# A change to a kernel

A Trainium2 kernel in raw Bass. Each change is traced through the code before it is run; then its result is given, and at the end why.

## The inputs

The reference program's inputs, by name, type and shape:

~~~text
x: float32 [4, 512, 512]
ctx_1024: float32 [4, 512, 256]
L0_attn_wq: float32 [512, 512]
L0_attn_wk: float32 [512, 512]
L0_attn_wv: float32 [512, 512]
L0_attn_wo: float32 [512, 512]
L0_attn_fq1_w: float32 [32, 32]
L0_attn_fq1_b: float32 [32]
L0_attn_fq2_w: float32 [32, 32]
L0_attn_fq2_b: float32 [32]
L0_attn_fk1_w: float32 [32, 32]
L0_attn_fk1_b: float32 [32]
L0_attn_fk2_w: float32 [32, 32]
L0_attn_fk2_b: float32 [32]
L0_attn_norm_w: float32 [32]
L0_xattn_in_proj_w: float32 [512, 256]
L0_xattn_conv_w: float32 [512, 1, 4]
L0_xattn_conv_b: float32 [512]
L0_xattn_x_proj_w: float32 [48, 512]
L0_xattn_dt_proj_w: float32 [512, 16]
L0_xattn_dt_proj_b: float32 [512]
L0_xattn_A_log: float32 [512, 16]
L0_xattn_D: float32 [512]
L0_ffn_gate_w: float32 [2048, 512]
L0_ffn_gate_b: float32 [2048]
L0_ffn_val_w: float32 [2048, 512]
L0_ffn_val_b: float32 [2048]
L0_ffn_out_w: float32 [512, 2048]
L0_ffn_out_b: float32 [512]
~~~

## The kernel

This version passes the check below. Parts that the changes do not touch are left out, as marked.

~~~python
from contextlib import ExitStack
import concourse.bass as bass
from concourse import mybir
fp32 = mybir.dt.float32
bf16 = mybir.dt.bfloat16
fp8 = mybir.dt.float8e4
ALU = mybir.AluOpType
ACT = mybir.ActivationFunctionType
AX = mybir.AxisListType
P = 128
BATCH, L, D = 4, 512, 512
CTX = 256
HEADS, DK = 16, 32
GROUPS = HEADS * DK // P
HPG = P // DK
TT = L // P
KT = D // P
N = 16
RANK = 16
TAPS = 4
# ... lines 21 to 24 left out
WPC = WCH // 3
SCALE = DK ** -0.5
# ... lines 27 to 30 left out
UNITS = 2 * N
TOTAL = BATCH * UNITS
W_IN, W_MISC, W_ATTN = 16 * 9, 16 * 9, 16 * 4
SETUP_V = 15
class Signal:
    def __init__(self, ctx, nc, name, per_row):
        self.sem = ctx.enter_context(nc.semaphore(name))
        self.per_row = per_row
    def at(self, b, n=None):
        return self.sem, b * self.per_row + (self.per_row if n is None else n)
class Banks:
    def __init__(self, ctx, nc, name, count, products):
        self.banks = [ctx.enter_context(nc.psum_tensor(f"{name}{k}", [P, 512], fp32)) for k in range(count)]
        self.full_sem = [ctx.enter_context(nc.semaphore(f"{name}{k}_full")) for k in range(count)]
        self.drained_sem = [ctx.enter_context(nc.semaphore(f"{name}{k}_drained")) for k in range(count)]
        self.place, self.order = {}, [key for key, _ in products]
        used, last = [0] * count, [-1] * count
        for i, (key, allowed) in enumerate(products):
            k = min(allowed, key=lambda k: last[k])
            assert key not in self.place
            self.place[key] = (k, used[k])
            used[k] += 1
            last[k] = i
        self.emitted = 0
    def begin(self, *key):
        assert self.order[self.emitted] == key, (self.order[self.emitted], key)
        self.emitted += 1
    def bank(self, *key):
        return self.banks[self.place[key][0]]
    def full(self, *key):
        return self.full_sem[self.place[key][0]]
    def drained(self, *key):
        return self.drained_sem[self.place[key][0]]
    def free_at(self, *key):
        k, r = self.place[key]
        return self.drained_sem[k], r
    def full_at(self, *key):
        k, r = self.place[key]
        return self.full_sem[k], r + 1
    def drained_at(self, *key):
        k, r = self.place[key]
        return self.drained_sem[k], r + 1
    def all_full_at(self, *keys):
        last = {}
        for key in keys:
            k, r = self.place[key]
            last[k] = max(last.get(k, -1), r)
        return [(self.full_sem[k], r + 1) for k, r in last.items()]
    def all_drained_at(self, *keys):
        last = {}
        for key in keys:
            k, r = self.place[key]
            last[k] = max(last.get(k, -1), r)
        return [(self.drained_sem[k], r + 1) for k, r in last.items()]
def quarters(half):
    return (2 * half, 2 * half + 1)
def front_products(b):
    return [(b, "xin", e) for e in range(KT)] + [(b, "xdbl")]
def attention_products(b):
    out = []
    for g in range(GROUPS):
        out += [(b, m, g) for m in ("q1", "q2", "k1", "k2")]
        if g + 1 < GROUPS:
            out += [(b, "q", g + 1)]
        if g:
            out += [(b, "ms", g - 1)]
        if b + 1 < BATCH and g == 2:
            out += [(b + 1, "dt", 0), (b + 1, "dt", 1)]
        out += [(b, "kfT", g), (b, "S", g, 0), (b, "S", g, 1), (b, "kv", g)]
        if g + 1 < GROUPS:
            out += [(b, "k", g + 1)]
        out += [(b, "o", g), (b, "S", g, 2), (b, "S", g, 3)]
        if g + 1 < GROUPS:
            out += [(b, "v", g + 1)]
        if b == 0 and g == 1:
            out += [(0, "gsum")]
    return out
def ffn_products(f, b):
    out = [(f, "rT")] + [(f, "xqT", k) for k in range(KT)]
    for t in range(TT):
        for c in range(HC):
            out += [(f, "G", t, c), (f, "V", t, c)]
            if t == TT - 1 and b is not None and b + 1 < BATCH:
                out += [(b + 1, "xin", c)]
            if t and c in (1, 2):
                out += [(f, "hT", t - 1, j) for j in quarters(c - 1)]
        if t:
# ... lines 118 to 136 stand in the diff
        out += on(every, [(f, "yT", t) for t in range(TT)])
        out += on(every, ffn_products(f, b if b < BATCH else None))
        if b < BATCH:
            out += on(every, [(b, "q", 0), (b, "k", 0)])
        out += on(every, [(f, "hT", TT - 1, j) for j in quarters(0)])
        if b + 1 < BATCH:
# ... lines 143 to 149 stand in the diff
    return out
FIRST_POINTS = [("r", i) for i in range(4)] + [("a", g, i) for g in range(GROUPS) for i in range(7)]
LATER_POINTS = ([("r", i) for i in range(8)]
                + [("f", t, i) for t in range(TT) for i in range(2 if t else 3)]
                + [("a", g, i) for g in range(GROUPS) for i in (0, 2, 4, 6)][:-1])
assert len(FIRST_POINTS) == len(LATER_POINTS) == UNITS
# ... lines 156 to 161 stand in the diff
def decoder_layer(nc, x, ctxT, wqT, wkT, wvT, woT, fmaps, fbias, normw, inT, convw, convb, xpT, dtpT, dtb, alog,
                  dskip, wffn, ffbias, outb, ident, ident16, id96, causal, headones, out, parts):
    ctx = ExitStack()
    with ctx:
        def sb(name, shape, dt=fp32):
            return ctx.enter_context(nc.sbuf_tensor(name, shape, dt))
        def signal(name, per_row):
            return Signal(ctx, nc, name, per_row)
        def once(name):
            return ctx.enter_context(nc.semaphore(name))
        WQ, WK, WV, WO = (sb(n, [P, KT, D]) for n in ("WQ", "WK", "WV", "WO"))
        FM = sb("FM", [P, 4, P])
        FB = sb("FB", [P, 4])
# ... lines 175 to 177 left out
        CW = sb("CW", [P, KT, TAPS])
        CB = sb("CB", [P, KT])
        WXP = sb("WXP", [P, KT, 2 * N + RANK])
        WDT = sb("WDT", [2 * N + RANK, D])
        DTB = sb("DTB", [P, KT])
        ACOL = sb("ACOL", [P, KT, N])
        DSK = sb("DSK", [P, KT])
        W8 = sb("W8", [P, WCH, 1024], fp8)
        BROW = sb("BROW", [P, HID], bf16)
        RP = sb("RP", [P, TT, 2, 64], bf16)
# ... lines 188 to 191 left out
        IDF = sb("IDF", [P, P])
        IDB = sb("IDB", [P, P], bf16)
        ID96 = sb("ID96", [96, 32], bf16)
        CAUSAL = sb("CAUSAL", [P, P])
        HONES = sb("HONES", [P, P])
        BIAS = sb("BIAS", [P, HID // 64])
        BREST = sb("BREST", [P, HID // 64])
        BPART = sb("BPART", [P, 3, HID // 64], bf16)
        EPSC = sb("EPSC", [P, 1])
        MAGICC = sb("MAGICC", [P, 1])
        MAGICN = sb("MAGICN", [P, 1])
        SHIFTC = sb("SHIFTC", [P, 1])
        ONEC = sb("ONEC", [P, 1])
        XBC = sb("XBC", [2 * N + RANK, L])
# ... lines 206 to 215 stand in the diff
        XNT = sb("XNT", [P, KT, L])
        OT = sb("OT", [P, KT, L])
        ARENA = sb("ARENA", [P, 6144])
        CT = X1[:, 0:CTX // P, :]
        DECAY, decay_before, turn = [], [], 0
        for u in range(TOTAL):
            point = (LATER_POINTS if u >= UNITS else FIRST_POINTS)[u % UNITS]
            if point in (("f", 1, 0), ("f", 1, 1)):
                DECAY.append(("OT", point[2]))
            else:
                DECAY.append(("DEC", turn % 4))
                turn += 1
            decay_before.append(max((m for m in range(u) if DECAY[m] == DECAY[u]), default=None))
# ... lines 229 to 237 left out
        KFN = part(3072, 512).rearrange("p (c d) -> p c d", c=TT)
        V = [part(3584 + 512 * i, 512).rearrange("p (c d) -> p c d", c=TT) for i in range(2)]
        ST = [part(4608 + 512 * i, 512) for i in range(2)]
        BCR = X1[0:32, 2, :]
        BC2 = X1[0:32, 3, 0:L // 2].bitcast(bf16)
# ... lines 243 to 245 left out
        Z = part(0, 2048).rearrange("p (t d) -> p t d", t=TT)
        KVB = part(5632, 384).rearrange("p (c d) -> p c d", c=3)
        XQT = part(1024, 1024, bf16).rearrange("p (k t) -> p k t", k=KT)
        G = [part(2048 + 512 * i, 512) for i in range(2)]
        HT = part(3072, 1024, bf16).rearrange("p (k t) -> p k t", k=HK)
# ... lines 251 to 265 left out
        RSTD = sb("RSTD", [P, TT])
        NMR = sb("NMR", [P, TT])
        AMX = sb("AMX", [P, TT])
        AMC = sb("AMC", [P, TT])
        RIN = sb("RIN", [P, TT])
        SXQ = sb("SXQ", [P, TT])
        SDQ = sb("SDQ", [P, 2, TT])
        RSC = sb("RSC", [P, TT, 2])
        RS2 = sb("RS2", [P, TT, 2])
        RS3 = sb("RS3", [P, TT, 2])
        HAM = sb("HAM", [P, 5, TT])
        SHO = sb("SHO", [P, TT])
        ABS = sb("ABS", [P, WCH])
        ASUM = sb("ASUM", [P, 3])
# ... lines 280 to 287 stand in the diff
        w_attn = once("w_attn")
        bias_parts = once("bias_parts")
        parts_stored = once("parts_stored")
        brow_loaded = once("brow_loaded")
        w_misc = once("w_misc")
        x_loaded = signal("x_loaded", 16)
        xb_loaded = signal("xb_loaded", 16)
        ctx_loaded = signal("ctx_loaded", 16)
        out_stored = signal("out_stored", 16 * TT)
        setup_v = once("setup_v")
        setup_a = once("setup_a")
        w_abs = [once(f"w_abs{i}") for i in range(len(ABS_STAGE))]
# ... lines 300 to 302 left out
        tern_done = once("tern_done")
        gam_step = once("gam_step")
        tap_done = signal("tap_done", KT)
        conv_step = signal("conv_step", KT * (TAPS - 2))
        u_ready = signal("u_ready", KT)
        split_step = signal("split_step", 5)
        bc_parts = signal("bc_parts", 1)
        dt_raw = signal("dt_raw", KT)
        ex_ready = signal("ex_ready", KT)
        series_ready = signal("series_ready", KT)
        ln_ready = signal("ln_ready", KT)
        sp_step = signal("sp_step", 3 * KT)
# ... lines 315 to 321 stand in the diff
        da_ready = signal("da_ready", UNITS)
        b_bcast = signal("b_bcast", UNITS)
        dbu_done = signal("dbu_done", UNITS)
        scan_done = signal("scan_done", UNITS)
        hc_done = signal("hc_done", UNITS)
        y_summed = signal("y_summed", UNITS)
        ln_stats = [signal(f"ln{i}_stats", 2 * TT) for i in range(3)]
        ln_log = [signal(f"ln{i}_log", 1) for i in range(3)]
        ln_rstd = [signal(f"ln{i}_rstd", 1) for i in range(3)]
        nmr_step = signal("nmr_step", 1)
        xn_ready = signal("xn_ready", TT)
        kv_step = signal("kv_step", GROUPS)
        kv_ready = signal("kv_ready", GROUPS)
# ... lines 335 to 341 stand in the diff
        rp_step = signal("rp_step", 5)
        h_step = signal("h_step", 6 * TT)
        hr_ready = signal("hr_ready", 2 * TT)
        bias_added = signal("bias_added", 1)
        block = ctx.enter_context(nc.Block())
        @block.sync
        def _(sp):
            def context(b):
                sp.dma_start(CT, ctxT[b].rearrange("(k p) t -> p k t", p=P)).then_inc(ctx_loaded.sem, 16)
            def c_row(u):
                b, _, n = unit(u)
                if u % UNITS == 0:
                    sp.wait_ge(*c_stored.at(b))
                if u >= 3:
                    sp.wait_ge(*hc_done.at(0, u - 2))
                sp.dma_start(CROW[u % 3][:, :], c_rows[b, n].partition_broadcast(P)).then_inc(c_loaded[u % 3].sem, 16)
            def store_c(b):
                sp.wait_ge(*R.drained_at(b, "xdbl"))
                sp.dma_start(c_rows[b], XBC[N:2 * N, :]).then_inc(c_stored.sem, 16)
# ... lines 361 to 381 left out
            for dst, src in ((WIN[:, :, :], inT.rearrange("(k p) n -> p k n", p=P)),
                             (CW[:, :, :], convw), (CB[:, :], convb),
                             (WXP[:, :, :], xpT.rearrange("(k p) n -> p k n", p=P)),
                             (WDT[2 * N:, :], dtpT), (DTB[:, :], dtb), (ACOL[:, :, :], alog), (DSK[:, :], dskip),
# ... lines 386 to 388 left out
            for dst, src in ((IDF[:, :], ident), (IDB[:, :], ident16), (CAUSAL[:, :], causal),
# ... lines 390 to 425 left out
            for b in range(1, BATCH):
                f = b - 1
                sp.wait_ge(*R.full_at(f, "o", GROUPS - 1))
                sp.dma_start(XB, x[b].rearrange("(t p) d -> p t d", p=P)).then_inc(xb_loaded.sem, 16)
                for j in range(UNITS):
# ... lines 431 to 440 left out
                    if b * UNITS + j + 3 < TOTAL:
# ... lines 442 to 448 left out
        def _(pe):
            def product(key, terms, ready=()):
# ... lines 451 to 453 left out
                for n, (o, lhs, rhs, start) in enumerate(terms):
                    last = pe.matmul(o, lhs, rhs, start=start, stop=n == len(terms) - 1)
                last.then_inc(R.full(*key), 1)
# ... lines 457 to 463 left out
            def xdbl(b):
                key = (b, "xdbl")
                product(key, over_k(R.bank(*key)[0:2 * N + RANK, :], [(WXP[:, k, :], U[:, k, :]) for k in range(KT)]),
                        [u_ready.at(b)])
            def step_size(b, e):
                key = (b, "dt", e)
                product(key, over_k(R.bank(*key)[:, :], [(WDT[2 * N:, e * P:(e + 1) * P], XBC[2 * N:, :])]),
                        [R.drained_at(b, "xdbl")])
            def transposes(key, source, ready):
# ... lines 473 to 476 left out
                for i in range(KT):
                    last = pe.transpose(o[:, i * P:(i + 1) * P], source(i), IDF[:, :])
                last.then_inc(R.full(*key), 1)
# ... lines 480 to 486 left out
            def v(b, g):
# ... lines 488 to 491 left out
                for t in range(TT):
                    for k in range(KT):
                        last = pe.matmul(o[:, t * P:(t + 1) * P], XNT[:, k, t * P:(t + 1) * P],
                                         WV[:, k, g * P:(g + 1) * P], start=k == 0, stop=k == KT - 1)
                last.then_inc(R.full(*key), 1)
# ... lines 497 to 502 left out
            def kv(b, g):
# ... lines 504 to 508 left out
                for c in range(TT - 1):
                    last = pe.matmul(o[:, c * P:(c + 1) * P], KFN[:, c, :], V[(g + 1) % 2][:, c, :], start=True, stop=True)
                last.then_inc(R.full(*key), 1)
            def scores(b, g, h):
# ... lines 513 to 518 left out
                for c in range(TT):
                    last = pe.matmul(o[:, c * P:(c + 1) * P], KF[rows, c * P:(c + 1) * P],
                                     QF[rows, c * P:(c + 1) * P], start=True, stop=True)
                last.then_inc(R.full(*key), 1)
            def attend(b, g, pair):
                key = (b, "o", g)
                o = R.bank(*key)
                if pair == 0:
# ... lines 527 to 529 left out
                    for c in range(1, TT):
                        pe.matmul(o[:, c * P:(c + 1) * P], KVB[:, c - 1, :], QF[:, c * P:(c + 1) * P],
                                  start=c == 1, stop=False, skip_group_check=True)
# ... lines 533 to 535 left out
                for c in range(TT):
                    for h in heads:
                        rows = slice(DK * h, DK * (h + 1))
                        last = pe.matmul(o[rows, c * P:(c + 1) * P], V[(g + 1) % 2][:, c, rows],
                                         ST[h % 2][:, c * P:(c + 1) * P], start=False, stop=True,
                                         skip_group_check=True)
                if pair:
                    last.then_inc(R.full(*key), 1)
            def mean_square(b, g):
                key = (b, "ms", g)
                product(key, over_k(R.bank(*key)[:, :], [(HONES[:, :], OT[:, g, :])]), [sq_ready.at(b, g + 1)])
            def project(b, t):
                key = (b, "wo", t)
                product(key, over_k(R.bank(*key)[:, :],
                                    [(OT[:, k, t * P:(t + 1) * P], WO[:, k, :]) for k in range(KT)]),
                        [R.drained_at(b, "o", GROUPS - 1)])
            def mixer_T(b, t):
                transposes((b, "yT", t), lambda e: Z[:, e, t * P:(t + 1) * P], [yg_ready.at(b)])
            def spread_b(u):
                b, _, n = unit(u)
                if u >= 2:
                    pe.wait_ge(*dbu_done.at(0, u - 1))
                if u % UNITS == 0:
# ... lines 559 to 586 stand in the diff
                R.begin(*key)
                pe.wait_ge(*R.free_at(*key))
                pe.wait_ge(*rp_step.at(f))
                for t in range(TT):
                    last = pe.transpose(o[:, t * P:(t + 1) * P], RP[:, t, :, :].rearrange("p g r -> p (g r)"),
                                        IDB[:, :])
                last.then_inc(R.full(*key), 1)
            def rows_T(f, k):
                transposes((f, "xqT", k), lambda t: OT[:, t, k * P:(k + 1) * P], [xr_ready.at(f)])
            def up(f, t, c):
                if t == 0 and c == 0:
                    pe.wait_ge(brow_loaded, 16 * 6)
                    for r in R.all_drained_at((f, "rT"), *((f, "xqT", k) for k in range(KT))):
                        pe.wait_ge(*r)
                for i, m in enumerate(("G", "V")):
# ... lines 602 to 607 left out
                    for k in range(KT):
                        w = W8[:, WPC * i + 2 * k + c // 2, (c % 2) * 512:(c % 2) * 512 + 512]
                        last = pe.matmul(o, XQT[:, k, t * P:(t + 1) * P], w, start=False, stop=k == KT - 1)
                    last.then_inc(R.full(*key), 1)
# ... lines 612 to 614 left out
            def down(f, t):
# ... lines 616 to 620 left out
                pe.matmul(o[:, 0:2], ZROW[:, :], ZROW[:, 0:2], start=True, stop=False,
                          skip_group_check=True)
                for k in range(HK):
                    last = pe.matmul(o, HT[:, k, :], W8[:, 2 * WPC + k // 2, (k % 2) * 512:(k % 2) * 512 + 512],
                                     start=False, stop=k == HK - 1, skip_group_check=True)
                last.then_inc(R.full(*key), 1)
            def attention(b):
                for g in range(GROUPS):
                    more = g + 1 < GROUPS
# ... lines 630 to 677 left out
                v(0, 0)
                units(0, "r", 2)
                for e in range(KT):
                    xin(1, e)
                units(0, "r", 3)
                xdbl(1)
                pe.wait_ge(setup_v, SETUP_V)
                attention(0)
            def step(b, f):
                new = b is not None
                front = new and b + 1 < BATCH
                mean_square(f, GROUPS - 1)
                if new:
# ... lines 691 to 698 stand in the diff
                    units(b, "r", 1)
                    units(b, "r", 2)
                    for k in range(KT):
# ... lines 702 to 709 stand in the diff
                units(b, "r", 6)
                scales_T(f)
                for k in range(KT):
                    rows_T(f, k)
                units(b, "r", 7)
                for t in range(TT):
                    for c in range(HC):
                        up(f, t, c)
                        if t == TT - 1 and front:
                            xin(b + 1, c)
                        if t and c in (1, 2):
                            for j in quarters(c - 1):
                                hidden_T(f, t - 1, j)
# ... lines 723 to 746 left out
        def _(act):
            def drain(key, dst, src):
                act.wait_ge(*R.full_at(*key))
                act.activation(dst, src, ACT.Copy).then_inc(R.drained(*key), 1)
            def tap(b, e):
# ... lines 752 to 754 left out
                act.activation(U[:, e, :], R.bank(b, "xin", e)[:, :], ACT.Identity, bias=CB[:, e:e + 1],
                               scale=CW[:, e, TAPS - 1:TAPS]).then_inc(tap_done.sem, 1)
            def silu_u(b, e):
                act.wait_ge(*R.drained_at(b, "xin", e))
                act.activation(U[:, e, :], U[:, e, :], ACT.Silu).then_inc(u_ready.sem, 1)
            def rstd(b, i):
# ... lines 761 to 763 left out
                act.activation(RSTD[:, :], LNV[:, :], ACT.Exp, scale=-0.5).then_inc(ln_rstd[i].sem, 1)
            def step_size(b, e):
# ... lines 766 to 773 left out
                act.activation(ex, ex, ACT.Exp, scale=-1.0).then_inc(ex_ready.sem, 1)
            def logs(b, e):
                if b:
                    act.wait_ge(*dbu_done.at(b - 1, N * (e // 2 + 1)))
                act.wait_ge(*ex_ready.at(b, e + 1))
                act.activation(DU[:, e, :], EXS[e], ACT.Square, bias=SHIFTC[:, :], scale=THIRD_ROOT)\
                   .then_inc(series_ready.sem, 1)
                act.activation(LOGS[e], EXS[e], ACT.Ln, bias=ONEC[:, :]).then_inc(ln_ready.sem, 1)
            def decay(u):
                b, h, n = unit(u)
                act.wait_ge(*dt_ready.at(b, 2 * h + 2))
                if DECAY[u][0] == "OT":
                    act.wait_ge(*ot_zeroed.at(b - 1))
                elif decay_before[u] is not None:
                    act.wait_ge(*scan_done.at(0, decay_before[u] + 1))
                to = decay_of(u)
                for i in range(2):
# ... lines 791 to 806 stand in the diff
                    return
# ... lines 808 to 817 stand in the diff
                    for m in tern_at(j - 1):
                        ternary(m)
            def values(b, g):
                drain((b, "v", g), V[(g + 1) % 2].rearrange("p c d -> p (c d)"), R.bank(b, "v", g)[:, :])
            def first_factor(b, g, i):
                name, dst = (("q1", T1), ("k1", T2))[i]
                act.wait_ge(*R.full_at(b, name, g))
                act.activation(dst, R.bank(b, name, g)[:, :], ACT.Identity, bias=FB[:, 2:3] if i else FBS[:, :],
                               scale=1.0 if i else SCALE).then_inc(R.drained(b, name, g), 1)
            def square(b, g):
                act.wait_ge(*R.full_at(b, "o", g))
                act.activation(OT[:, g, :], R.bank(b, "o", g)[:, :], ACT.Square).then_inc(sq_ready.sem, 1)
            def rms(b, g):
                key = (b, "ms", g)
                act.wait_ge(*R.full_at(*key))
                act.activation(OT[:, g, :], R.bank(*key)[:, :], ACT.Ln, bias=EPSC[:, :], scale=1.0 / DK)\
                   .then_inc(R.drained(*key), 1)
                act.wait_ge(*R.drained_at(*key))
                act.activation(OT[:, g, :], OT[:, g, :], ACT.Exp, scale=-0.5).then_inc(rms_ready.sem, 1)
            def gate_z(b, t):
                act.wait_ge(*nmr_step.at(b, 1))
                act.activation(Z[:, t, :], X1[:, t, :], ACT.Silu, bias=NMR[:, t:t + 1],
                               scale=RSTD[:, t:t + 1]).then_inc(sz_ready.sem, 1)
# ... lines 841 to 845 left out
            def integers(key, dst):
                act.wait_ge(*R.full_at(*key))
                act.activation(dst, R.bank(*key)[:, :], ACT.Identity, bias=MAGICN[:, :])\
# ... lines 849 to 852 left out
            def gate(f, t, c):
# ... lines 854 to 857 left out
                act.activation(G[n % 2], R.bank(f, "G", t, c)[:, :], ACT.Silu, scale=SDQ[:, 0, t:t + 1])\
                   .then_inc(R.drained(f, "G", t, c), 1)
            def round_rows(f):
                act.wait_ge(*q_step.at(f, 4))
                for t in range(TT):
                    act.activation(OT[:, t, :], OT[:, t, :], ACT.Identity, bias=MAGICC[:, :], scale=SXQ[:, t:t + 1])\
                       .then_inc(xr_ready.sem, 1)
            def round_hidden(f, t):
                act.wait_ge(*h_step.at(f, 6 * (t + 1)))
                for half in range(2):
                    h = hidden_half(t, half)
                    act.activation(h, h, ACT.Identity, bias=MAGICC[:, :], scale=HAM[:, 3, t:t + 1])\
                       .then_inc(hr_ready.sem, 1)
            def ternary(j):
# ... lines 872 to 874 left out
                act.activation(W8[:, j, :], TERN_STAGE[tern_buffer(j)], ACT.Identity, bias=MAGICN[:, :],
# ... lines 876 to 890 left out
            def x_proj(b):
                drain((b, "xdbl"), XBC[:, :], R.bank(b, "xdbl")[0:2 * N + RANK, :])
            def attention(b, f):
                for g in range(GROUPS):
                    more = g + 1 < GROUPS
# ... lines 896 to 923 left out
                square(b, GROUPS - 1)
            def first_row():
                tap(0, 0)
                tap(0, 1)
                tap(0, 2)
                silu_u(0, 0)
                tap(0, 3)
                for e in range(1, KT):
                    silu_u(0, e)
                x_proj(0)
                exp_and_log()
                rstd(0, 0)
                step_size(0, 0)
                for e in range(1, KT):
                    step_size(0, e)
                    logs(0, e - 1)
# ... lines 940 to 947 stand in the diff
                units(0, "r", 1)
                values(0, 0)
                units(0, "r", 2)
                for e in range(KT):
                    tap(1, e)
                units(0, "r", 3)
# ... lines 954 to 959 stand in the diff
                new = b is not None
                front = new and b + 1 < BATCH
                rms(f, GROUPS - 1)
                if new:
                    units(b, "r", 0)
                    for e in (2, 3):
                        step_size(b, e)
                    units(b, "r", 1)
                    rstd(b, 0)
# ... lines 969 to 976 stand in the diff
                exp_and_log()
                if new:
                    normed_columns(b)
                units(b, "r", 3)
                units(b, "r", 4)
                units(b, "r", 5)
# ... lines 983 to 989 stand in the diff
                units(b, "r", 7)
                rows_T(f)
                if new:
                    for i in (10, 11, 12):
                        decay(b * UNITS + i)
                    act.preload_act_table_set("silu_and_others")
                for t in range(TT):
                    for c in range(HC):
                        gate(f, t, c)
                        if t == TT - 1 and front:
                            tap(b + 1, c)
                        if t and c in (1, 2):
                            for j in quarters(c - 1):
                                hidden_T(f, t - 1, j)
                        if t == TT - 1 and front and c:
                            silu_u(b + 1, c - 1)
                    if new:
                        round_hidden(f, t)
                        if t == 1:
                            exp_and_log()
                            for i in (13, 14, 15, 16):
                                decay(b * UNITS + i)
# ... lines 1012 to 1017 stand in the diff
                    decay(b * UNITS + 17)
                    decay(b * UNITS + 18)
                for j in quarters(0):
                    hidden_T(f, TT - 1, j)
                if front:
                    x_proj(b + 1)
                for j in quarters(1):
                    hidden_T(f, TT - 1, j)
                if new:
                    values(b, 0)
                    attention(b, f)
            act.wait_ge(w_in, W_IN)
            exp_and_log()
            act.activation(ACOL[:, :, :], ACOL[:, :, :], ACT.Exp).then_inc(setup_a, 1)
            act.wait_ge(setup_v, 5)
            first_row()
            for b in range(1, BATCH):
                step(b, b - 1)
            step(None, BATCH - 1)
        @block.gpsimd
        def _(pool):
            def bias(f):
                pool.wait_ge(*xn2_ready.at(f))
                pool.tensor_tensor(X2[:, :, :], X2[:, :, :], OUTB[:, :].unsqueeze(1).broadcast_to([P, TT, D]),
                                   ALU.add).then_inc(bias_added.sem, 1)
# ... lines 1043 to 1051 stand in the diff
                    bias(u // UNITS - 1)
            bias(BATCH - 1)
        @block.vector
        def _(dve):
            def setup():
                done = 0
                def step(ins, hold=True):
                    nonlocal done
                    done += 1
                    ins.then_inc(setup_v, 1)
                    if hold:
                        dve.wait_ge(setup_v, done)
                step(dve.memset(EPSC[:, :], EPS), False)
# ... lines 1065 to 1073 left out
                step(dve.tensor_scalar(ACOL[:, :, :], ACOL[:, :, :], -1.0, None, ALU.mult), False)
# ... lines 1075 to 1089 left out
            def more_setup(step):
                dve.wait_ge(w_misc, W_MISC)
                step(dve.tensor_scalar(FBS[:, :], FB[:, 0:1], SCALE, None, ALU.mult), False)
                dve.wait_ge(w_attn, W_ATTN)
                step(dve.tensor_scalar(WO[:, :, :], WO[:, :, :], NW[:, 0:1], None, ALU.mult), False)
                step(dve.memset(ZROW[:, :], 0.0), False)
            def flat(a):
                return a[:, :, :].rearrange("p a b -> p (a b)")
# ... lines 1098 to 1104 left out
            def normed(b, i, src, ready):
                dve.wait_ge(*ln_rstd[i].at(b))
                dst = src if i == 0 else OT
                for t in range(TT):
                    dve.tensor_scalar(dst[:, t, :], src[:, t, :], MV[:, t, 0:1], RSTD[:, t:t + 1],
                                      ALU.subtract, ALU.mult).then_inc(ready.sem, 1)
            def conv(b, e):
                dve.wait_ge(*tap_done.at(b, e + 1))
                x_in = R.bank(b, "xin", e)
                for s in range(1, TAPS):
                    if s > 1:
                        dve.wait_ge(*conv_step.at(b, e * (TAPS - 2) + s - 1))
                    ins = dve.scalar_tensor_tensor(U[:, e, s:], x_in[:, 0:L - s], CW[:, e, TAPS - 1 - s:TAPS - s],
                                                   U[:, e, s:], ALU.mult, ALU.add)
# ... lines 1119 to 1132 left out
            def softplus(b, e):
                ex, s, lg = EXS[e], DU[:, e, :], LOGS[e]
                dve.wait_ge(*series_ready.at(b, e + 1))
                dve.scalar_tensor_tensor(s, s, 1.0 - 0.75 ** 2 / 3, ex, ALU.add, ALU.mult).then_inc(sp_step.sem, 1)
                dve.wait_ge(*ln_ready.at(b, e + 1))
                dve.scalar_tensor_tensor(lg, ex, SMALL, lg, ALU.is_lt, ALU.add).then_inc(sp_step.sem, 1)
                dve.wait_ge(*sp_step.at(b, 3 * e + 2))
                dve.tensor_tensor(s, s, lg, ALU.min).then_inc(sp_step.sem, 1)
                dve.wait_ge(*sp_step.at(b, 3 * e + 3))
                dve.wait_ge(*R.drained_at(b, "dt", e))
                dve.tensor_tensor(DT[:, e, :], DT[:, e, :], s, ALU.add).then_inc(dt_ready.sem, 1)
                dve.wait_ge(*dt_ready.at(b, e + 1))
                dve.tensor_tensor(s, DT[:, e, :], U[:, e, :], ALU.mult).then_inc(du_ready.sem, 1)
            def inputs_b(u):
# ... lines 1147 to 1161 stand in the diff
                if u is None:
                    return
                scan(u)
                if u + 1 < TOTAL:
                    inputs_b(u + 1)
                if b == 0:
                    if u == 14:
                        absolute_sums()
                    if u == 17:
                        ternary_scales()
                    for m in tern_at(u):
                        ternary(m)
            def feature(b, g, i):
# ... lines 1175 to 1177 left out
                dve.scalar_tensor_tensor(dst, R.bank(b, two, g)[:, :], FB[:, bias:bias + 1], t, ALU.add, ALU.mult)\
                   .then_inc(R.drained(b, two, g), 1)
            def states(b, g):
                dve.wait_ge(*R.full_at(b, "kv", g))
                kv = R.bank(b, "kv", g)[:, 0:3 * P].rearrange("p (c d) -> p c d", c=TT - 1)
                dve.tensor_tensor(KVB, kv, HONES[:, :].unsqueeze(1).broadcast_to([P, TT - 1, P]), ALU.mult)\
                   .then_inc(R.drained(b, "kv", g), 1)
                dve.wait_ge(*R.drained_at(b, "kv", g))
                dve.tensor_tensor(KVB[:, 1, :], KVB[:, 1, :], KVB[:, 0, :], ALU.add).then_inc(kv_step.sem, 1)
                dve.wait_ge(*kv_step.at(b, g + 1))
                dve.tensor_tensor(KVB[:, 2, :], KVB[:, 2, :], KVB[:, 1, :], ALU.add).then_inc(kv_ready.sem, 1)
            def masked(b, g, c):
                dve.wait_ge(*R.full_at(b, "S", g, c))
                dve.tensor_tensor(ST[c % 2].rearrange("p (h q) -> p h q", h=HPG),
                                  R.bank(b, "S", g, c)[:, :].rearrange("p (h q) -> p h q", h=HPG),
                                  CAUSAL[:, :].unsqueeze(1).broadcast_to([P, HPG, P]), ALU.mult)\
                   .then_inc(R.drained(b, "S", g, c), 1)
            def head_norm(b, g):
                dve.wait_ge(*rms_ready.at(b, g + 1))
                dve.tensor_tensor(OT[:, g, :], R.bank(b, "o", g)[:, :], OT[:, g, :], ALU.mult)\
                   .then_inc(R.drained(b, "o", g), 1)
            def row_scales(f):
# ... lines 1200 to 1207 left out
                dve.tensor_scalar(SXQ[:, :], RIN[:, :], 127.0, None, ALU.mult).then_inc(q_step.sem, 1)
                dve.wait_ge(*q_step.at(f, 4))
                for i in range(2):
                    dve.tensor_scalar(SDQ[:, i, :], AMC[:, :], GA127[:, i:i + 1], None, ALU.mult)\
                       .then_inc(q_step.sem, 1)
                    dve.tensor_scalar(RSC[:, :, i], SXQ[:, :], GAI[:, i:i + 1], None, ALU.mult)\
# ... lines 1214 to 1227 left out
            def gated(f, t, c):
# ... lines 1229 to 1234 left out
                dve.scalar_tensor_tensor(h, R.bank(f, "V", t, c)[:, :],
                                         SDQ[:, 1, t:t + 1], G[(t * HC + c) % 2], ALU.mult, ALU.mult)\
# ... lines 1237 to 1242 left out
            def hidden_scales(f, t):
# ... lines 1244 to 1250 left out
                dve.tensor_scalar(SHO[:, t:t + 1], HAM[:, 1, t:t + 1], GA127[:, 2:3], None, ALU.mult)\
                   .then_inc(h_step.sem, 1)
                dve.wait_ge(*h_step.at(f, s + 5))
                dve.tensor_scalar(HAM[:, 3, t:t + 1], HAM[:, 2, t:t + 1], 127.0, None, ALU.mult)\
                   .then_inc(h_step.sem, 1)
            def round_hidden(f, t):
                dve.wait_ge(*h_step.at(f, 6 * (t + 1)))
                for half in range(2):
                    h = hidden_half(t, half)
                    dve.tensor_scalar(h, h, HAM[:, 3, t:t + 1], MAGIC, ALU.mult, ALU.add).then_inc(hr_ready.sem, 1)
            def result(f, t):
# ... lines 1262 to 1264 left out
                dve.scalar_tensor_tensor(X2[:, t, :], R.bank(f, "O", t)[:, :], SHO[:, t:t + 1], X2[:, t, :],
                                         ALU.mult, ALU.add).then_inc(R.drained(f, "O", t), 1)
            def absolute_sums():
                dve.wait_ge(abs_done, WCH)
                dve.tensor_reduce(ASUM[:, :], ABS[:, :].rearrange("p (w c) -> p w c", w=3), AX.X, ALU.add)\
                   .then_inc(gam_step, 1)
            def ternary_scales():
                dve.wait_ge(*R.full_at(0, "gsum"))
                dve.tensor_scalar(GAM[:, :], R.bank(0, "gsum")[:, 0:3], 1.0 / (HID * D), 1e-5, ALU.mult, ALU.max)\
# ... lines 1274 to 1276 left out
                dve.tensor_scalar(GA127[:, :], GAM[:, :], 1.0 / 127, None, ALU.mult).then_inc(gam_step, 1)
                dve.wait_ge(gam_step, 3)
            def ternary(j):
                src, w = TERN_STAGE[tern_buffer(j)], j // WPC
                loads = sum(tern_buffer(m) == tern_buffer(j) for m in range(j + 1))
                dve.wait_ge(w_tern[tern_buffer(j)], 16 * loads)
                dve.tensor_scalar(src, src, GAI[:, w:w + 1], MAGIC, ALU.mult, ALU.add).then_inc(tern_step, 1)
                dve.wait_ge(tern_step, 2 * j + 1)
                dve.tensor_scalar(src, src, MAGIC - 1.0, MAGIC + 1.0, ALU.max, ALU.min).then_inc(tern_step, 1)
            def residual(f, t):
                dve.wait_ge(*R.full_at(f, "wo", t))
                if t == 0:
                    dve.wait_ge(*x_loaded.at(f))
                dve.tensor_tensor(X1[:, t, :], R.bank(f, "wo", t)[:, :], X1[:, t, :], ALU.add)\
                   .then_inc(R.drained(f, "wo", t), 1)
            def gate_shift(f):
                dve.wait_ge(*ln_rstd[1].at(f))
                dve.scalar_tensor_tensor(NMR[:, :], MV[:, :, 0], -1.0, RSTD[:, :], ALU.mult, ALU.mult)\
# ... lines 1295 to 1302 stand in the diff
                    dve.wait_ge(*out_stored.at(f - 1))
                dve.tensor_tensor(X2[:, t, :], R.bank(f, "yT", t)[:, :], X1[:, t, :], ALU.add)\
                   .then_inc(R.drained(f, "yT", t), 1)
            def rows_norm(b):
                dve.wait_ge(*xb_loaded.at(b))
                for t in range(TT):
                    sums(b, 0, XB, t)
                aggregate(b, 0)
            def attention(b):
                for g in range(GROUPS):
                    feature(b, g, 0)
                    units(b, "a", g, 0)
                    feature(b, g, 1)
# ... lines 1316 to 1353 left out
            def step(b, f):
# ... lines 1355 to 1357 left out
                head_norm(f, GROUPS - 1)
# ... lines 1359 to 1430 left out
def kernel(**inputs):
# ... lines 1432 to 1436 left out
    at = {k[8:]: v for k, v in a.items() if k.startswith("L0_attn_")}
# ... lines 1438 to 1470 left out
    args["out"] = nc.dram_tensor("out_dram", (BATCH, L, D), fp32, kind="ExternalOutput").ap()
# ... lines 1472 to 1474 left out
~~~

## The check

Each version is built for the chip and then run in the instruction-level simulator with its race detector on. The run must end, and the outputs must be finite and agree with the reference within bounds. A version can fail by a data race, a semaphore race, a deadlock, NaN or inf, wrong values, a read of memory that it has not written, or a refusal by the build. The simulator fills memory that was never written with NaN and refuses most reads of bytes that still belong to an earlier tile.

## Change 1, to the kernel above

~~~diff
--- before.py
+++ after.py
@@ -118,19 +118,19 @@
             out += [(f, "O", t - 1)]
     return out
 def all_products():
-    every, three, last = (0, 1, 2, 3), (0, 1, 2), (3,)
+    every, five, last = (0, 1, 2, 3, 4, 5), (0, 1, 2, 3, 4), (5,)
     def on(banks, keys):
         return [(key, banks) for key in keys]
     def attention(b):
-        return [(key, last if key[1] == "o" else three) for key in attention_products(b)]
+        return [(key, last if key[1] == "o" else five) for key in attention_products(b)]
     out = on(every, front_products(0) + [(0, "dt", e) for e in range(KT)] + [(0, "xnT", k) for k in range(KT)])
-    out += on(three, [(0, "q", 0), (0, "k", 0), (0, "v", 0)] + front_products(1))
+    out += on(five, [(0, "q", 0), (0, "k", 0), (0, "v", 0)] + front_products(1))
     out += attention(0)
     for b in range(1, BATCH + 1):
         f = b - 1
-        out += on(three, [(f, "ms", GROUPS - 1)])
+        out += on(five, [(f, "ms", GROUPS - 1)])
         if b < BATCH:
-            out += on(three, [(b, "dt", 2), (b, "dt", 3)])
+            out += on(five, [(b, "dt", 2), (b, "dt", 3)])
         out += on(every, [(f, "wo", t) for t in range(TT)])
         if b < BATCH:
             out += on(every, [(b, "xnT", k) for k in range(KT)])
@@ -143,7 +143,7 @@
             out += on(every, [(b + 1, "xdbl")])
         out += on(every, [(f, "hT", TT - 1, j) for j in quarters(1)])
         if b < BATCH:
-            out += on(three, [(b, "v", 0)])
+            out += on(five, [(b, "v", 0)])
         out += on(every, [(f, "O", TT - 1)])
         if b < BATCH:
             out += attention(b)
@@ -156,6 +156,8 @@
 UNIT_AT = [{p: b * UNITS + j for j, p in enumerate(LATER_POINTS if b else FIRST_POINTS)} for b in range(BATCH)]
 def unit_at(b, point):
     return None if b is None else UNIT_AT[b].get(point)
+def accumulator(u):
+    return u // N % 3
 def unit(u):
     b, j = divmod(u, UNITS)
     return b, j // N, j % N
@@ -206,10 +208,10 @@
         DT = sb("DT", [P, KT, L])
         DU = sb("DU", [P, KT, L])
         BC3 = [sb(f"BC3{i}", [96, L], bf16) for i in range(2)]
-        YACC = sb("YACC", [P, KT, L])
+        ACC = [sb(f"ACC{i}", [P, 2, L]) for i in range(3)]
         U = sb("U", [P, KT, L])
         DEC = [sb(f"DEC{i}", [P, 2, L]) for i in range(4)]
-        W = [sb(f"W{i}", [P, 2, L]) for i in range(4)]
+        W = [sb(f"W{i}", [P, 2, L]) for i in range(3)]
         CROW = [sb(f"CROW{i}", [P, L]) for i in range(3)]
         X1 = sb("X1", [P, TT, D])
         X2 = sb("X2", [P, TT, D])
@@ -280,8 +282,7 @@
         GAM = sb("GAM", [P, 3])
         GAI = sb("GAI", [P, 3])
         GA127 = sb("GA127", [P, 3])
-        R = Banks(ctx, nc, "bank", 4, all_products())
-        Y = [ctx.enter_context(nc.psum_tensor(f"Y{i}", [P, 512], fp32)) for i in range(2)]
+        R = Banks(ctx, nc, "bank", 6, all_products())
         PB = [ctx.enter_context(nc.psum_tensor(f"PB{i}", [P, 512], fp32)) for i in range(2)]
         c_rows = nc.dram_tensor("c_rows", (BATCH, N, L), fp32).ap()
         w_in = once("w_in")
@@ -315,7 +316,6 @@
         dt_ready = signal("dt_ready", KT)
         du_ready = signal("du_ready", KT)
         y_init = signal("y_init", KT)
-        y_copied = signal("y_copied", KT)
         ot_zeroed = signal("ot_zeroed", 1)
         c_stored = signal("c_stored", 16)
         c_loaded = [signal(f"c_loaded{i}", 0) for i in range(3)]
@@ -335,7 +335,7 @@
         sq_ready = signal("sq_ready", GROUPS)
         rms_ready = signal("rms_ready", GROUPS)
         sz_ready = signal("sz_ready", TT)
-        yg_ready = signal("yg_ready", 1)
+        yg_ready = signal("yg_ready", 2)
         xn2_ready = signal("xn2_ready", TT)
         q_step = signal("q_step", 8)
         xr_ready = signal("xr_ready", 4)
@@ -559,28 +559,12 @@
                     pe.wait_ge(*bc_parts.at(b))
                 pe.matmul(PB[u % 2][:, :], ID96[:, n:n + 1].broadcast_to([96, P]), BC3[b % 2][:, :],
                           start=True, stop=True).then_inc(b_bcast.sem, 1)
-            def sum_outputs(u):
-                b, h, n = unit(u)
-                pe.wait_ge(*hc_done.at(0, u + 1))
-                if n == 0 and u:
-                    pe.wait_ge(*y_copied.at(0, 2 * (u // N)))
-                for i in range(2):
-                    last = pe.matmul(Y[i][:, :], IDF[:, :], W[u % 4][:, i, :], start=n == 0, stop=n == N - 1,
-                                     skip_group_check=True)
-                last.then_inc(y_summed.sem, 1)
-                if n == 12:
-                    pe.wait_ge(*y_init.at(b))
-                    for i in range(2):
-                        pe.matmul(Y[i][:, :], IDF[:, :], YACC[:, 2 * h + i, :], start=False, stop=False,
-                                  skip_group_check=True)
             def units(b, *point):
                 u = unit_at(b, point)
                 if u is None:
                     return
                 if u + 2 < TOTAL:
                     spread_b(u + 2)
-                if u >= 2:
-                    sum_outputs(u - 2)
             def scales_T(f):
                 key = (f, "rT")
                 o = R.bank(*key)[:, :].bitcast(bf16)
@@ -691,8 +675,6 @@
                     step_size(b, 2)
                     step_size(b, 3)
                     units(b, "r", 0)
-                else:
-                    sum_outputs(TOTAL - 2)
                 for t in range(TT):
                     project(f, t)
                 if new:
@@ -702,8 +684,6 @@
                         normed_T(b, k)
                     units(b, "r", 3)
                     units(b, "r", 4)
-                else:
-                    sum_outputs(TOTAL - 1)
                 for t in range(TT):
                     mixer_T(f, t)
                 units(b, "r", 5)
@@ -791,16 +771,14 @@
                     e = 2 * h + i
                     last = act.activation(to[:, i, 1:], DT[:, e, 1:], ACT.Exp, scale=ACOL[:, e, n:n + 1])
                 last.then_inc(da_ready.sem, 1)
-            def skip_term(b):
-                if b:
+            def skip_term(b, h):
+                act.wait_ge(*u_ready.at(b))
+                if h and b:
                     act.wait_ge(*yg_ready.at(b - 1))
-                for e in range(KT):
-                    act.activation(YACC[:, e, :], U[:, e, :], ACT.Identity, scale=DSK[:, e:e + 1])\
+                for i in range(2):
+                    e = 2 * h + i
+                    act.activation(ACC[(2 * b + h) % 3][:, i, :], U[:, e, :], ACT.Identity, scale=DSK[:, e:e + 1])\
                        .then_inc(y_init.sem, 1)
-            def copy_outputs(b, h):
-                act.wait_ge(*y_summed.at(b, N * (h + 1)))
-                for i in range(2):
-                    act.activation(YACC[:, 2 * h + i, :], Y[i][:, :], ACT.Copy).then_inc(y_copied.sem, 1)
             def units(b, *point):
                 u = unit_at(b, point)
                 if u is None:
@@ -808,10 +786,6 @@
                 j = u % UNITS
                 if u + 2 < TOTAL:
                     decay(u + 2)
-                if j == 17:
-                    copy_outputs(b, 0)
-                if j == 1 and b:
-                    copy_outputs(b - 1, 1)
                 if b == 0:
                     for i in abs_at(j):
                         abs_sums(i)
@@ -940,8 +914,9 @@
                 logs(0, KT - 1)
                 decay(0)
                 decay(1)
+                skip_term(0, 0)
                 normed_columns(0)
-                skip_term(0)
+                skip_term(0, 1)
                 units(0, "r", 0)
                 act.wait_ge(setup_v, SETUP_V)
                 projections(0)
@@ -954,6 +929,7 @@
                 for e in range(KT):
                     silu_u(1, e)
                 exp_and_log()
+                skip_term(1, 0)
                 x_proj(1)
                 attention(0, None)
             def step(b, f):
@@ -969,8 +945,6 @@
                     for e in (2, 3):
                         logs(b, e)
                     units(b, "r", 2)
-                else:
-                    copy_outputs(f, 1)
                 rstd(f, 1)
                 for t in range(TT):
                     gate_z(f, t)
@@ -983,7 +957,7 @@
                 rstd(f, 2)
                 units(b, "r", 6)
                 if new:
-                    skip_term(b)
+                    skip_term(b, 1)
                 else:
                     act.preload_act_table_set("silu_and_others")
                 round_rows(f)
@@ -1012,6 +986,7 @@
                             act.preload_act_table_set("silu_and_others")
                 if front:
                     silu_u(b + 1, KT - 1)
+                    skip_term(b + 1, 0)
                 if new:
                     projections(b)
                     exp_and_log()
@@ -1043,9 +1018,17 @@
             def outputs_c(u):
                 pool.wait_ge(*scan_done.at(0, u + 1))
                 pool.wait_ge(*c_loaded[u % 3].at(0, 16 * (u // 3 + 1)))
-                w = W[u % 4][:, :, :]
+                w = W[u % 3][:, :, :]
                 pool.tensor_tensor(w, w, CROW[u % 3][:, :].unsqueeze(1).broadcast_to([P, 2, L]), ALU.mult)\
                     .then_inc(hc_done.sem, 1)
+                b, h, n = unit(u)
+                acc = ACC[accumulator(u)][:, :, :]
+                pool.wait_ge(*hc_done.at(0, u + 1))
+                if n == 0:
+                    pool.wait_ge(*y_init.at(b, 2 * h + 2))
+                else:
+                    pool.wait_ge(*y_summed.at(0, u))
+                pool.tensor_tensor(acc, acc, w, ALU.add).then_inc(y_summed.sem, 1)
             for u in range(TOTAL):
                 outputs_c(u)
                 if u >= UNITS and u % UNITS == 7:
@@ -1147,15 +1130,15 @@
                 b, h, n = unit(u)
                 dve.wait_ge(*b_bcast.at(0, u + 1))
                 dve.wait_ge(*du_ready.at(b, 2 * h + 2))
-                if u >= 4:
-                    dve.wait_ge(*y_summed.at(0, u - 3))
-                dve.tensor_tensor(W[u % 4][:, :, :], DU[:, 2 * h:2 * h + 2, :],
+                if u >= 3:
+                    dve.wait_ge(*y_summed.at(0, u - 2))
+                dve.tensor_tensor(W[u % 3][:, :, :], DU[:, 2 * h:2 * h + 2, :],
                                   PB[u % 2][:, :].unsqueeze(1).broadcast_to([P, 2, L]), ALU.mult)\
                    .then_inc(dbu_done.sem, 1)
             def scan(u):
                 dve.wait_ge(*dbu_done.at(0, u + 1))
                 dve.wait_ge(*da_ready.at(0, u + 1))
-                w = flat(W[u % 4])
+                w = flat(W[u % 3])
                 dve.tensor_tensor_scan(w, flat(decay_of(u)), w, 0.0, ALU.mult, ALU.add).then_inc(scan_done.sem, 1)
             def units(b, *point):
                 u = unit_at(b, point)
@@ -1295,8 +1278,10 @@
                    .then_inc(nmr_step.sem, 1)
             def gate_mixer(f):
                 dve.wait_ge(*sz_ready.at(f))
-                dve.wait_ge(*y_copied.at(f))
-                dve.tensor_tensor(Z, YACC[:, :, :], Z, ALU.mult).then_inc(yg_ready.sem, 1)
+                dve.wait_ge(*y_summed.at(f))
+                for h in range(2):
+                    dve.tensor_tensor(Z[:, 2 * h:2 * h + 2, :], ACC[(2 * f + h) % 3][:, :, :], Z[:, 2 * h:2 * h + 2, :],
+                                      ALU.mult).then_inc(yg_ready.sem, 1)
             def add_mixer(f, t):
                 dve.wait_ge(*R.full_at(f, "yT", t))
                 if t == 0 and f:
~~~

### Trace

1. Hunk by hunk.
- `all_products`: the banks become 0 to 5; "o" is confined to bank 5 and `three` becomes `five`.
- `accumulator(u)` is new: `u // N % 3`.
- `YACC` gives way to `ACC[0..2]`, and `W` shrinks from 4 to 3.
- `R` grows to 6 banks and `Y` goes.
- `y_copied` goes, and `yg_ready` has 2 per row.
- PE loses `sum_outputs` and its calls.
- ACT: `skip_term(b, h)` writes half a row into an `ACC`, its calls move, and `copy_outputs` goes.
- Pool: each unit adds `W[u % 3]` into its `ACC` and increments `y_summed`.
- DVE: the W ring is 3 deep, and `gate_mixer` reads two `ACC` buffers.

2. Space. PSUM was 4 + 2 (`Y`) + 2 (`PB`) = 8 banks and is now 6 + 2 = 8. `YACC` was 4·512·4 = 8192 bytes per partition; three `ACC` are 12288, so +4096. One `W` less is −4096. SBUF is unchanged. Semaphores: four more for the banks, one less for `y_copied`. The total is partly in unseen lines; the Trainium skill gives 256 per core, and the printed names are well below that.

3. Do the new Pool operands hold? `acc` and `w` are [P, 2, L] fp32 in SBUF, with no PSUM, so GpSimd may take them. The add reads the `w` that the preceding Pool multiply wrote. The Trainium skill's GPSIMD page says consecutive Pool instructions are no barrier between cores. Here `pool.wait_ge(*hc_done.at(0, u + 1))` stands between them, and `hc_done` has had exactly u + 1 increments by then. For n > 0 `y_summed.at(0, u)` covers the read of `acc` after unit u−1's add.

4. At n = 0 the accumulator must have been initialised. `y_init` has KT = 4 per row. ACT's order is (0,0), (0,1), (1,0), (1,1), (2,0), … with two increments each. u = 0 waits 0·4+2 = 2; u = 16 waits 4; u = 32 waits 6; u = 112 (b=3, h=1) waits 16. The first pair is `skip_term(0,0)`, and the last is `skip_term(3,1)`. Each threshold is met exactly by the intended pair. The index `(2b+h) % 3` equals `u // 16 % 3`: u = 48 gives 0, and (1,1) gives 3 % 3 = 0. Writer and adder agree.

5. Can `skip_term` overwrite an `ACC` still being read? (b,1) reuses the buffer of (b−1,0). It waits `yg_ready.at(b - 1)` = 2b, which is both halves of `gate_mixer(b-1)`. (b,0) for b ≥ 2 reuses (b−2,1) and has no such wait in itself: `if h and b`. Its call sits at the end of `step(b-1, b-2)`, where ACT has already issued `skip_term(b-1, 1)`, which waited `yg_ready.at(b-2)`. For b = 2 that is value 2, reached in `step(1, 0)` before `skip_term(2,0)` writes buffer 1. That gate in turn waited for every Pool add of its row. `skip_term(1,0)` takes buffer 2, unused so far. The suspicion closes on ACT's queue plus that wait.

6. Reads of `U`. `skip_term` waits `u_ready.at(b)` = 4(b+1), so all four Silus are done. `skip_term(b,1)` at ("r",6) still precedes `tap(b + 1, c)` on ACT, with `round_rows(f)` between them: PE waits for its `xr_ready` in `rows_T` before the `xin` product that `tap` waits for. In the first row `skip_term(0,1)` precedes `tap(1, e)`, and here too PE waits for a later ACT drain before the `xin(1, e)` product: that of xnT, issued after `skip_term(0,0)`, for e = 0 and 1, and that of `q` 0 for e = 2 and 3. No `U` is lost early.

7. W ring. `inputs_b(u)` for u = 3 waits `y_summed.at(0, 1)`, so unit 0's add, the last reader of `W[0]`, is complete. u = 4 waits 2; u = 127 waits 125, which is unit 124, and 124 % 3 = 127 % 3 = 1. `scan` uses the same index. The ring is sound.

8. Removed waits. `sum_outputs` made PE wait on `hc_done`; does anything lean on it through PE? The sharpest place is `XBC`: `x_proj(1)` overwrites it while `store_c(0)` may still be reading it by DMA. The old chain was: PE units ("r",3) waited `hc_done` ≥ 2, so C rows were loaded and `c_stored` was met. The new chain: `units(0,"r",3)` does `spread_b(5)`, which waits `dbu_done.at(0, 4)`; the fourth W input is u = 3, which waits `y_summed` ≥ 1, hence `hc_done` ≥ 1, `c_loaded[0]`, and `c_row(0)` behind `c_stored.at(0)`. `xdbl(1)` follows on PE and `x_proj(1)` waits for it to be full. By this chain the order survives, and only because the ring is 3 deep.

9. Later rows: at `x_proj(b+1)`, ACT has issued `decay(32b+18)`, which waited for a scan well into row b (the ring is 4 deep). That scan needs W inputs behind `y_summed` of row b, hence `c_stored.at(b)`. Also for DVE: PE's `spread_b(u+2)` knows `dbu_done` u + 1, which comes after scan u−1 and so is stronger than the old scan u−2.

10. Deadlock? Pool stops after unit 32b+7 in `bias(f)`, waiting for `xn2_ready`. DVE then needs `y_summed` of 32b+8 first at `inputs_b(32b+11)`, issued in unit 10, ("f", 0, 2). The FFN products need `xr_ready`, after the `xn2` rows, so by then `normed` has long been issued as far as the printed order shows. Unit 16's add needs `skip_term(b,1)`, which ACT issues at ("r",6); it needs `gate_mixer(f)`, which needs `y_summed` = 32b. Those adds need nothing of row b's second half. Units 32b to 32b+7 need `skip_term(b,0)`, issued in the preceding step. No cycle is visible; the sync lines 431 to 440, which decide how late a C row may come, are left out.

11. Banks. Least-recent choice over five instead of three makes each product wait on an older one. After "o"(3) come S, S, ms, dt, dt on five other banks, so `wo` 0 takes bank 5; `project` already waits `drained_at(b, "o", 3)`. Without dt (last step) `wo` 0 takes an older bank. First "o": bank 5 held dt 0, then xnT 2, both drained early. Buffers such as `ST`, `KVB`, `V` are re-used behind PE's program order: S(g,2) follows the pair-0 attend, so `masked` writing `ST[0]` is ordered without the scarcity of banks. `attend` still opens with `start=c == 1`, clearing its bank's bits, so the former Y banks' history does not matter.

12. `gate_mixer` waits `y_summed.at(f)` = 32(f+1), all adds of the row; shapes are [P, 2, 512] on both sides. `mixer_T` waits `yg_ready.at(b)` = 2b+2, both halves. Values: skip term plus 16 state products per half, the same sum as before in fp32.

13. Weighing. No fault is found. The riskiest new access is `skip_term(b+1, 0)` writing an `ACC` without its own wait; the line that closes it is `act.wait_ge(*yg_ready.at(b - 1))` in `skip_term(b, 1)`, earlier on the same queue. What remains is the W ring's shorter slack against unseen sync lines, a possible hang. The forecast is a pass.

Verdict before the run: it passes the check (chance of passing: 85 in 100).

### Result

The version passed the check. It also gave the right result on a Trainium2 chip.

## Why change 1 passed

A near version failed with a data race:

~~~text
RaceCondition: Single-core race (core 0)
READ(U) without proper synchronization with prior op WRITE(U) which is Activation instruction #66, but this READ is only synchronized with Activation instructions through #64.
Prior Instruction I-4735 : ACT Activation wait:S[bank4_drained]>=3 out=[dt.float32@U_set:[[2048, 128], [1, 512]]] in=[dt.float32@U_set:[[2048, 128], [1, 512]], 0, 1, 0] func=ActivationFunctionType.Silu  update:S[u_ready]++1
Current Instruction I-4743 : ACT Activation out=[dt.float32@ACC2_set:[[1024, 128], [1, 512]]] in=[dt.float32@U_set:[[2048, 128], [1, 512]], 0, dt.float32@DSK_set:[[4, 128], [1, 1]], 0] func=ActivationFunctionType.Identity  update:S[y_init]++1
~~~

From that version to this one:

~~~diff
--- before.py
+++ after.py
@@ -773,4 +773,5 @@
                 last.then_inc(da_ready.sem, 1)
             def skip_term(b, h):
+                act.wait_ge(*u_ready.at(b))
                 if h and b:
                     act.wait_ge(*yg_ready.at(b - 1))
~~~

The easiest place to break is `skip_term` reading `U` on the same engine that wrote it. `silu_u` writes `U[:, e, :]` on ACT and increments `u_ready`. `skip_term(1, 0)` stands after the four `silu_u(1, e)` calls and `exp_and_log()`, but before `x_proj(1)`. The line that keeps it right is `act.wait_ge(*u_ready.at(b))`: 8 for row 1, met only when all eight Silus of two rows have finished.

The near version differs by that line alone. Its message pairs I-4735, a Silu writing `U` after `bank4_drained` >= 3, with I-4743, an Identity reading `U` into `ACC2`. By `all_products`, bank 4 holds xdbl, xnT 1, then `(1, "xin", 0)`, so the write is `silu_u(1, 0)`. ACC2 is (2·1+0) % 3, so the read is `skip_term(1, 0)`, likely with e = 0. The read was synchronized with Activation instructions only through #64; the Silu is #66.

The deciding rule comes from the message: issue order on ACT does not order a read after a write; a completion wait or an explicit drain must. For row 0 and for each `skip_term(b, 1)` an `x_proj` stands between. It waits for `xdbl`, whose product waits `u_ready.at(b)` on PE. Only the h = 0 calls from row 1 on stand before it.

The trace in hindsight. The forecast was right. Step 6 decided it: it quoted the `u_ready` wait and its value 4(b+1), although step 13 ranked the `ACC` reuse as riskier than this read of `U`. Step 5 says the `skip_term(b, 0)` call "sits at the end of `step(b-1, b-2)`"; in fact `projections`, `values` and `attention` follow it there. Its conclusion stands, since `skip_term(b-1, 1)` is earlier on ACT. The pass settles, for the simulator, step 10's doubt about a hang, which rested on left-out sync lines, and step 2's unformed semaphore total. Step 8's claim that by its chain the `XBC` order survives "only because the ring is 3 deep" was not run with another depth and leans on left-out sync lines. The chip result was reported separately and was right.

To carry over. When an operation is moved ahead of the step whose cross-engine wait had covered its operand, check that a wait, for example on the producer's own semaphore, or an explicit drain still covers the producer, even when producer and reader share the ACT queue.
